# A change to a kernel

A Trainium2 kernel in Tile. Each change is traced through the code before it is run; then its result is given, and at the end why.

## The inputs

The reference program's inputs, by name, type and shape:

~~~text
x: float32 [64, 64, 256]
cond_1024: float32 [64, 256]
L0_cond_conv_b: float32 [256]
L0_cond_Wp: float32 [256, 128]
L0_cond_bp: float32 [128]
L0_cond_Ws: float32 [256, 64]
L0_cond_bs: float32 [64]
L0_cond_A_log: float32 [64]
L0_cond_dt_log: float32 [64]
L0_cond_Wo: float32 [64, 256]
L0_cond_bo: float32 [256]
L0_attn_query_proj: float32 [16, 16, 256]
L0_attn_key_proj: float32 [16, 16, 256]
L0_attn_value_proj: float32 [16, 64, 256]
L0_attn_output_proj: float32 [256, 16, 64]
L0_cond2_weight: float32 [256, 256]
L0_ffn_norm1_w: float32 [256]
L0_ffn_w1: float32 [1024, 256]
L0_ffn_act_scale: float32 [1]
L0_ffn_act_bias: float32 [1]
L0_ffn_norm2_w: float32 [1024]
L0_ffn_w2: float32 [256, 1024]
L1_cond_Wx: float32 [256, 256]
L1_cond_Wh: float32 [256, 256]
L1_cond_b: float32 [256]
L1_attn_W_in: float32 [256, 1024]
L1_attn_W_conv: float32 [512, 1, 4]
L1_attn_b_conv: float32 [512]
L1_attn_W_xproj: float32 [512, 48]
L1_attn_W_dt: float32 [16, 512]
L1_attn_b_dt: float32 [512]
L1_attn_A_log: float32 [512, 16]
L1_attn_D: float32 [512]
L1_attn_W_out: float32 [512, 256]
L1_cond2_W_router: float32 [8, 512]
L1_cond2_router_bias: float32 [8]
L1_cond2_s_w1: float32 [2, 512, 256]
L1_cond2_s_w3: float32 [2, 512, 256]
L1_cond2_s_w2: float32 [2, 256, 512]
L1_cond2_r_w1: float32 [8, 256, 256]
L1_cond2_r_w2: float32 [8, 256, 256]
L1_ffn_Wg: float32 [8, 256]
L1_ffn_W1: float32 [8, 704, 256]
L1_ffn_W2: float32 [8, 704, 256]
L1_ffn_W3: float32 [8, 256, 704]
~~~

## The kernel

This version passes the check below. Parts that the changes do not touch are left out, as marked.

~~~python
import math
from collections import deque
from contextlib import ExitStack, contextmanager
from itertools import chain, cycle, islice, repeat
from types import SimpleNamespace
import concourse.bass as bass
import concourse.tile as tile
from concourse import mybir
from concourse.bass import ts
from concourse.masks import make_identity
from concourse._compat import with_exitstack
F32 = mybir.dt.float32
# ... lines 13 to 16 left out
AX = mybir.AxisListType
PSUM = bass.MemoryType.PSUM
P = 128
B, L, D = 64, 64, 256
NT = B * L
CH = 512
NCH = NT // CH
KD = D // P
CB = CH // L
# ... lines 26 to 28 left out
def setup(ctx, tc, a):
    nc = tc.nc
    g = SimpleNamespace(nc=nc, tc=tc, a=a)
    const = ctx.enter_context(tc.tile_pool(name="const", bufs=1))
    g.ident = const.tile([P, P], F32, name="ident")
    make_identity(nc, g.ident)
    g.identb = const.tile([P, P], BF16, name="identb")
    make_identity(nc, g.identb)
    g.ones = const.tile([P, 1], F32, name="one")
# ... lines 38 to 46 left out
def banks(g):
    stack = ExitStack()
    g.psum, g.tag = stack.enter_context(g.tc.tile_pool(name="psum", bufs=4, space=PSUM)), None
# ... lines 50 to 52 left out
    before = g.psum
    with g.tc.tile_pool(name="pairs", bufs=2, space=PSUM) as g.psum:
# ... lines 55 to 63 left out
    nc.scalar.activation(t1, t1, AF.Exp, scale=-1.0)
# ... lines 65 to 91 left out
    w.col = pool.tile([P, 5], F32, name="col")
    for h in range(2):
        r = slice(h * N, (h + 1) * N)
        for i, src in enumerate((a["bp"][0:N], a["bp"][N : 2 * N], a["bs"], a["A_log"], a["dt_log"])):
            nc.sync.dma_start(w.col[r, i : i + 1], column(src))
    return w
def conditioned_scan(g, keep, loads, between):
# ... lines 99 to 102 left out
    with tc.tile_pool(name="cv", bufs=1) as cvp:
        cv = cvp.tile([P, B, P], F32, name="cv")
        with tc.tile_pool(name="toeplitz", bufs=1) as tp:
# ... lines 106 to 125 left out
        with tc.tile_pool(name="scan", bufs=1) as sp, tc.tile_pool(name="conv", bufs=2) as cp2:
# ... lines 127 to 165 left out
                t2 = cp2.tile([P, CB, L], F32, name="t2")
# ... lines 167 to 171 left out
def attention_loads(g, pool, raw):
# ... lines 173 to 175 left out
    HK, HV = w.H * w.K, w.H * w.V
    w.raw = raw.tile([P, KD, 2 * HK + HV], F32, name="Wraw")
    for src, n0 in ((a["WqT"], 0), (a["WkT"], HK), (a["WvT"], 2 * HK)):
# ... lines 179 to 187 left out
def attention_weights(g, pool, raw, w):
    nc, a = g.nc, g.a
    HK, HV = w.H * w.K, w.H * w.V
# ... lines 191 to 195 left out
    W, Wo, bo = w.raw, w.Wo, w.bo
    ps = bank(g)
# ... lines 198 to 200 left out
    ps = bank(g)
# ... lines 202 to 204 left out
    ps = bank(g, (P, HV // P, L))
# ... lines 206 to 209 left out
    ps = bank(g)
# ... lines 211 to 214 left out
    some = raw.tile([P, KD + 1], F32, name="some")
    nc.vector.tensor_scalar(some[:, :KD], bo, 0.0, None, ALU.not_equal)
    nc.vector.tensor_reduce(some[:, KD:], some[:, :KD], AX.X, ALU.add)
    ps = bank(g)
# ... lines 219 to 236 left out
def value_weights(g, w, v, out, scale=1.0):
    nc = g.nc
    for i in range(0, w.H // 2, 2):
        ps = bank(g, (P, 2, D), tag="acc")
# ... lines 241 to 250 left out
    rows = p_keys.tile([P, NT // CH, 2, P], F32, name="keys")
# ... lines 252 to 256 left out
        ps = bank(g, (P, 2, 2, P), tag="acc")
# ... lines 258 to 261 left out
    (some,) = nc.values_load_multi_w_load_instructions(wa.any, min_val=0, max_val=D)[1]
    with tc.If(some > 0), tc.tile_pool(name="bias", bufs=1) as kp, pairs_of_banks(g):
# ... lines 264 to 267 left out
        made = iter((lambda: value_weights(g, wa, bv, c, 1.0 / L),))
# ... lines 269 to 279 left out
def project(g, wa, cs2, u, v, part):
    nc = g.nc
    UT = CH // 2
    HK = wa.H * wa.K
# ... lines 284 to 286 left out
    ps = [bank(g, (P, 2, UT)) for _ in range(2)]
# ... lines 288 to 304 left out
def attend(g, wa, cs2, units, keys, M, beside, last):
    nc, tc = g.nc, g.tc
    H = wa.H
    HK = H * wa.K
    UT = CH // 2
# ... lines 310 to 313 left out
    with (
        tc.tile_pool(name="at2", bufs=2) as p2,
        tc.tile_pool(name="at3", bufs=3) as p3,
    ):
# ... lines 318 to 371 left out
        for u in range(NU):
            now, nxt = SimpleNamespace(**vars(units[u % 2])), units[(u + 1) % 2]
            now.o = p2.tile([P, H // 2, 2, UT], F32, name="oT")
# ... lines 375 to 387 left out
        for _ in chain.from_iterable(out):
# ... lines 389 to 407 left out
def ternary(g, pool, w, ones, name):
# ... lines 409 to 412 left out
    def pieces():
# ... lines 414 to 429 left out
    w.w1q, w.m1, one = ternary(g, pool, w.w1, ones, "w1")
    w.w2q, w.m2, two = ternary(g, pool, w.w2, ones, "w2")
# ... lines 432 to 441 left out
        ps = bank(g)
# ... lines 443 to 446 left out
def ffn0(g, w):
# ... lines 448 to 454 left out
    with (
        tc.tile_pool(name="f1", bufs=1) as p1,
        tc.tile_pool(name="f2", bufs=2) as p2,
        tc.tile_pool(name="f3", bufs=3) as p3,
    ):
        w1q, m1, w2q, m2, ys, d = w.w1q, w.m1, w.w2q, w.m2, w.ys, w.d
# ... lines 461 to 570 left out
def rnn(g, w, hs):
    nc = g.nc
    xv = g.xT.rearrange("p k (b t) -> p k b t", t=L)
    TB = 4
    order = lambda ins: g.tc.stamp_issue_order_token(ins.ins, "recurrence")
    def ahead(t0, ps):
        for o in range(KD):
            for k in range(KD):
                ins = nc.tensor.matmul(
# ... lines 580 to 584 left out
                    skip_group_check=True,
# ... lines 586 to 589 left out
    now = banks_()
    for _ in ahead(0, now):
        pass
    for t0 in range(0, L, TB):
        after = banks_()
        pieces = ahead(t0 + TB, after) if t0 + TB < L else iter(())
        for t in range(t0, t0 + TB):
            for k in range(KD):
                prev = hs[:, k, :, t - 1] if t else g.condT[:, k, :]
                for o in range(KD):
                    ins = nc.tensor.matmul(
                        now[o][:, t - t0, :],
# ... lines 602 to 605 left out
                        skip_group_check=True,
                    )
                    order(ins)
            for o in range(KD):
# ... lines 610 to 615 stand in the diff
    w.I = a["m_xproj"].shape[0]
    w.S = a["m_A_log"].shape[1]
    w.R = a["m_W_dt"].shape[0]
    w.NI = w.I // P
    w.Win = pool.tile([P, KD, 2 * w.I], F32, name="Win")
    nc.sync.dma_start(w.Win, a["m_W_in"].rearrange("(k p) n -> p k n", p=P))
    w.Wxp = pool.tile([P, w.NI, w.R + 2 * w.S], F32, name="Wxp")
    nc.sync.dma_start(w.Wxp, a["m_xproj"].rearrange("(k p) n -> p k n", p=P))
    w.Wdt = pool.tile([w.R, w.I], F32, name="Wdt")
    nc.sync.dma_start(w.Wdt, a["m_W_dt"])
    w.Wout = pool.tile([P, w.NI, D], F32, name="mWout")
    nc.sync.dma_start(w.Wout, a["m_W_out"].rearrange("(k p) n -> p k n", p=P))
    w.taps = pool.tile([P, w.NI, 4], F32, name="taps")
    nc.sync.dma_start(w.taps, a["m_conv_w"].rearrange("(k p) n -> p k n", p=P))
# ... lines 630 to 637 stand in the diff
    nc, tc = g.nc, g.tc
    NI, S, R = w.NI, w.S, w.R
# ... lines 640 to 686 stand in the diff
                    nc.tensor.matmul(ps, w.Win[:, k, ts(i, P)], hs2[:, k, tok], start=(k == 0), stop=(k == KD - 1))
                    if k == 0:
                        yield MID
                acc = v.xc[:, i, :]
                nc.scalar.activation(acc, ps, AF.Identity, bias=w.col[:, 0, i : i + 1], scale=w.taps[:, i, 3:4])
                for s in range(1, 4):
                    to = seq(acc)[:, :, s:]
                    nc.vector.scalar_tensor_tensor(
                        to, seq(ps)[:, :, : L - s], w.taps[:, i, 3 - s : 4 - s], to, ALU.mult, ALU.add
                    )
                yield
            nc.scalar.activation(v.xc, v.xc, AF.Silu)
            yield
            ps = one()
            for i in range(NI):
                nc.tensor.matmul(ps[:W, :], w.Wxp[:, i, :], v.xc[:, i, :], start=(i == 0), stop=(i == NI - 1))
                if i < NI - 1:
                    yield MID
            nc.scalar.copy(v.dbc, ps[:W, :])
            v.B = tc.dram_tile((S, CH), F32, name=f"B{c}")
            nc.sync.dma_start(v.B, v.dbc[R : R + S, :])
            r = slice(C0, W)
            nc.scalar.copy(v.parts[32 : 32 + S, :], ps[r, :])
            nc.vector.tensor_sub(ps[r, :], ps[r, :], v.parts[32 : 32 + S, :])
            nc.scalar.copy(v.parts[0:S, :], ps[r, :])
# ... lines 712 to 721 stand in the diff
                    nc.scalar.activation(z[:, i, :], ps, AF.Relu, bias=w.col[:, 1, i0 + i : i0 + i + 1])
# ... lines 723 to 738 stand in the diff
            v.sz.append(sz)
            for i in range(PI):
                ps = one()
                for k in range(KD):
                    nc.tensor.matmul(ps, w.Win[:, k, ts(NI + i0 + i, P)], hs2[:, k, ts(c, CH)], start=(k == 0), stop=(k == KD - 1))
                    if k == 0:
                        yield MID
                nc.scalar.copy(sz[:, i, :], ps)
                if i < PI - 1:
# ... lines 748 to 878 stand in the diff
HR = TR // 2
NHT = NE
EARLY = 8
assert EARLY * TR <= NT - NE * (TR - 1)
def top2_masks(g, pool, sel, rank, n, first_rank):
# ... lines 884 to 887 left out
    rk = rank.unsqueeze(1).to_broadcast([P, n, NE])
    wide = lambda t: t.unsqueeze(2).to_broadcast([P, n, NE])
    for i, to in enumerate((first, second)):
        nc.vector.tensor_reduce(m, sel, AX.X, ALU.max)
        nc.vector.tensor_tensor(to, sel, wide(m), ALU.is_equal)
# ... lines 893 to 915 left out
        rows = NE * chunks * CH
# ... lines 917 to 921 left out
def packed(g):
    nc, tc, a = g.nc, g.tc, g.a
    H = a["moe_r1"].shape[1] // NE
    moe = tc.dram_tile((NE, P, KD * H + H // P * D), F32, name="moe_w")
    HID = a["ffn1_W1"].shape[2]
# ... lines 927 to 929 left out
    ffn1 = tc.dram_tile((NE, P, KD * 2 * HID + (full + 1) * D), F32, name="ffn1_w")
    for e in range(NE):
# ... lines 932 to 942 left out
        src = a["ffn1_W1"][e].rearrange("(k p) n -> p k n", p=P)
        nc.sync.dma_start(w12[:, :, :HID], src)
        src = a["ffn1_W2"][e].rearrange("(k p) n -> p k n", p=P)
# ... lines 946 to 952 left out
class Routing:
    def __init__(self, g, pool, x, name, chunks, lots):
        nc = g.nc
        self.g, self.x, self.name = g, x, name
        self.c0, n = chunks
        self.reg, self.ntl, self.ntt = n * CH, 2 * n * CH // TR, n * TT
        self.sent, self.made = [], []
        self.taken = None
        self.y = g.tc.dram_tile((2 * NT + 2 * TR * (self.ntl + NHT), D), F32, name=f"{name}_y")
        tile = lambda shape, dt, n: pool.tile(shape, dt, name=f"{name}_{n}")
        self.before = tile([P, P], BF16, "before")
        self.ones = tile([P, P], BF16, "onesb")
        nc.gpsimd.memset(self.ones, 1.0)
        nc.gpsimd.affine_select(
            out=self.before, in_=self.ones, compare_op=ALU.is_gt, fill=0.0, base=0, pattern=[[1, P]], channel_multiplier=-1
        )
        self.region = tile([P, NE], F32, "region")
        self.rank = tile([P, NE], F32, "rank")
        for e in range(NE):
            nc.gpsimd.memset(self.region[:, e : e + 1], float(e * self.reg))
            nc.gpsimd.memset(self.rank[:, e : e + 1], float(NE - e))
        self.number = tile([P, self.ntt], F32, "number")
        nc.gpsimd.iota(
            self.number, [[2 * P, self.ntt]], base=0, channel_multiplier=2, allow_small_or_imprecise_dtypes=True
        )
        self.seen = tile([P, NE], F32, "seen")
        nc.gpsimd.memset(self.seen, 0.0)
        self.goes_on = {}
        for n in lots:
            t = self.goes_on[n] = tile([P, NE, n], F32, f"goes_on{n}")
            nc.gpsimd.memset(t, 1.0)
            nc.gpsimd.memset(t[:, :, 0:1], 0.0)
        self.row = tile([P, 2, self.ntt], mybir.dt.int32, "row")
    def choose(self, t0, sel, tags, work):
# ... lines 987 to 995 left out
        upto = work.tile([P, NE, n], F32, name="upto")
        flat = lambda t: t.rearrange("p e t -> p (e t)")
        by = lambda t: t.rearrange("p t e -> p e t")
# ... lines 999 to 1005 left out
        ps = bank(self.g, (P, n, NE))
        nc.tensor.matmul(ps, self.before, both, start=True, stop=False)
        nc.tensor.matmul(ps, self.ones, front, start=False, stop=True)
        at = work.tile([P, n, NE], F32, name="at")
        nc.vector.tensor_tensor(at, ps, wide(self.region), ALU.add)
        rowf = work.tile([P, 2, n], F32, name="rowf")
        for j in range(2):
            to = work.tile([P, n, NE], F32, name="to")
# ... lines 1014 to 1028 left out
    def send(self, c, rows):
        c -= self.c0
        for t in range(TT):
            for j in range(2):
                to = self.row[:, j, c * TT + t : c * TT + t + 1]
                i = self.g.nc.gpsimd.indirect_dma_start(
                    out=self.x, out_offset=bass.IndirectOffsetOnAxis(ap=to, axis=0), in_=rows[:, t, :], in_offset=None
                )
                self.free(i.ins, "in", self.sent)
            yield
    def read(self, out, row, n, sent=None):
# ... lines 1040 to 1042 left out
        self.after(i.ins, sent or self.sent)
    def give(self, to, y):
        i = self.g.nc.gpsimd.indirect_dma_start(
            out=self.y, out_offset=bass.IndirectOffsetOnAxis(ap=to, axis=0), in_=y, in_offset=None
        )
        self.free(i.ins, "out", self.made)
    def fetch(self, c, rows):
        c -= self.c0
        src = self.y[c * 2 * CH : (c + 1) * 2 * CH, :].rearrange("(t p j) d -> p t j d", p=P, j=2)
        i = self.g.nc.sync.dma_start(rows, src)
        self.after(i.ins, self.made)
    def listed(self, work, out, parts):
        nc = self.g.nc
# ... lines 1056 to 1062 stand in the diff
            nc.gpsimd.iota(e, [[0, n], [1, NE]], base=0, channel_multiplier=0, allow_small_or_imprecise_dtypes=True)
            nc.vector.tensor_tensor(inside, i, tall(lo), ALU.is_ge)
            nc.vector.tensor_tensor(t, i, tall(hi), ALU.is_lt)
            nc.vector.tensor_mul(inside, inside, t)
            nc.vector.tensor_mul(e, e, inside)
            nc.vector.tensor_tensor(i, i, tall(lo), ALU.subtract)
            nc.vector.tensor_scalar(i, i, float(rows), None, ALU.mult)
            nc.vector.tensor_tensor(i, i, tall(row), ALU.add)
# ... lines 1071 to 1077 stand in the diff
        nc.vector.tensor_scalar(rank, lists[:, 0, :], -1.0, float(NE), ALU.mult, ALU.add)
        nc.vector.tensor_copy(table, lists)
    def tables(self, pool, n, name):
        return (
            pool.tile([P, 2, n], mybir.dt.int32, name=f"{self.name}_{name}"),
            pool.tile([P, n], F32, name=f"{self.name}_{name}_rank"),
        )
    def counts(self, work):
        nc = self.g.nc
        ps = bank(self.g, (P, NE))
        total = work.tile([P, NE], BF16, name="total")
        nc.vector.tensor_copy(total, self.seen)
        nc.tensor.matmul(ps, self.ones, total, start=True, stop=True)
# ... lines 1091 to 1095 left out
    def ends(self, work, count, name):
        nc = self.g.nc
        one = work.tile([P, NE], F32, name=f"one{name}")
# ... lines 1099 to 1103 left out
    def early(self, pool):
# ... lines 1105 to 1107 left out
        with self.g.tc.tile_pool(name=f"{self.name}_table0", bufs=1) as work:
# ... lines 1109 to 1121 left out
    def tiles(self, pool):
        nc = self.g.nc
        ntl = self.ntl - (EARLY if self.taken is not None else 0)
        out = self.tables(pool, ntl + NHT, "tiles")
        with self.g.tc.tile_pool(name=f"{self.name}_table", bufs=1) as work:
            n, first_t = self.counts(work)
            col = lambda name: work.tile([P, NE], F32, name=name)
            nk = self.reg // TR
            unit = work.tile([P, NE, 2, nk], F32, name="unit")
# ... lines 1131 to 1156 left out
def scores(g, work, W, x, bias=None, one=False):
    nc = g.nc
    ps = bank(g)
# ... lines 1160 to 1175 left out
class Experts:
    def __init__(self, g, pools, packed):
        self.g, self.packed = g, packed
        self.p2, self.p3, self.py, self.pw = pools
    def run(self, sections):
# ... lines 1181 to 1196 left out
        def turn(v):
            S = v.S
# ... lines 1199 to 1204 left out
            pick = self.p2.tile([P, TR // P, 2], F32, name="pick")[:, :S]
            nc.vector.tensor_scalar(pick[:, :, 0], v.x[:, :, RANK], v.rank, None, ALU.is_equal)
            nc.vector.tensor_scalar(pick[:, :, 1], v.x[:, :, RANK], v.rank, None, ALU.not_equal)
            v.to = self.py.tile([P, TR // P], mybir.dt.int32, name="to")[:, :S]
            at = self.p2.tile([P, TR // P], F32, name="at")[:, :S]
# ... lines 1210 to 1215 left out
        def down(v):
            y = self.py.tile([P, TR // P, D], F32, name="gy")
            po = [bank(g, (P, D), tag="acc") for _ in range(v.S)]
            parts = [self.parts(v, s) for s in range(v.S)]
# ... lines 1220 to 1234 left out
        tiles = order()
        ahead = deque()
# ... lines 1237 to 1240 left out
        for _ in range(self.AHEAD):
# ... lines 1242 to 1244 left out
        while ahead:
            yield TILE
            now = ahead.popleft()
# ... lines 1248 to 1254 left out
def in_order(tc, ap, engines, most):
    ins, values = tc.nc.values_load_multi_w_load_instructions(
# ... lines 1257 to 1265 left out
class Gelu(Experts):
    AHEAD = 4
    def weights(self, v, w):
# ... lines 1269 to 1274 left out
        ps = bank(self.g, (P, n, TR))[:, :, : v.rows]
# ... lines 1276 to 1281 left out
    def parts(self, v, s):
        return [(v.h[:, j, ts(s, P)], v.w2[:, j, :]) for j in range(self.H // P)]
class Swiglu(Experts):
    AHEAD = 2
    def weights(self, v, w):
        HID = self.g.a["ffn1_W1"].shape[2]
# ... lines 1288 to 1291 left out
    def up(self, v):
# ... lines 1293 to 1295 left out
        for i in range(full + 1):
# ... lines 1297 to 1306 left out
            else:
# ... lines 1308 to 1312 left out
                for j in range(v.S):
                    nc.vector.tensor_mul(v.h[ts(j, H2), i, ts(j, P)], s[H2:, ts(j, P)], ps[H2:, 0, ts(j, P)])
            yield
    def parts(self, v, s):
        got = [(v.h[:, i, ts(s, P)], v.w3[:, i, :]) for i in range(self.full)]
        r = ts(s, P // 2)
        return got + [(v.h[r, self.full, ts(s, P)], v.w3[r, self.full, :])]
# ... lines 1320 to 1329 stand in the diff
        self.rb = pool.tile([P, NE], F32, name="rbias")
        nc.sync.dma_start(self.rb, a["moe_rb"].partition_broadcast(P))
        for n in ("s1", "s3", "s2"):
            src = a[f"moe_{n}"]
            t = shared.tile([P, src.shape[0] // P, src.shape[1]], F32, name=f"moe_{n}")
            nc.sync.dma_start(t, src.rearrange("(k p) n -> p k n", p=P))
            setattr(self, n, t)
        ps = bank(g)
        for k in range(KD):
            nc.tensor.matmul(ps[:NE, :B], self.Wr[:, KD + k, :], g.condT[:, k, :], start=(k == 0), stop=(k == KD - 1))
        self.cond = pool.tile([NE, B], F32, name="rcond")
        nc.vector.tensor_copy(self.cond, ps[:NE, :B])
# ... lines 1342 to 1360 stand in the diff
        t0 = i * n
        s = work.tile([P, n, NE], F32, name="score")
        nc.scalar.activation(s, self.score[:, t0 : t0 + n, :], AF.Sigmoid)
        sel = work.tile([P, n, NE], F32, name="gsel")
        nc.vector.tensor_tensor(sel, s, self.rb.unsqueeze(1).to_broadcast([P, n, NE]), ALU.add)
        tags = self.tags[:, t0 : t0 + n, :]
        masks = yield from self.routings[i].choose(t0, sel, tags, work)
        yield
        two = work.tile([P, n, 2], F32, name="two")
        for j in range(2):
            mine = work.tile([P, n, NE], F32, name="mine")
            nc.vector.tensor_mul(mine, s, masks[j])
            nc.vector.tensor_reduce(two[:, :, j], mine, AX.X, ALU.add)
        den = work.tile([P, n], F32, name="den")
        big = work.tile([P, n], F32, name="big")
        nc.vector.tensor_add(den, two[:, :, 0], two[:, :, 1])
        nc.gpsimd.tensor_scalar(big, den, 1e-9, 0.25, ALU.is_gt, ALU.mult)
        nc.gpsimd.tensor_scalar(den, den, 1e-9, None, ALU.add)
        nc.vector.reciprocal(den, den)
        nc.vector.tensor_mul(den, den, big)
        nc.gpsimd.tensor_scalar(big, big, -0.5, 0.125, ALU.mult, ALU.add)
        wide = lambda t: t.unsqueeze(2).to_broadcast([P, n, 2])
# ... lines 1383 to 1394 stand in the diff
            ps = bank(g, (P, 2, D))
            for t in range(2):
                for k in range(KD):
                    nc.tensor.transpose(ps[:, t, ts(k, P)], x[:, k, ts(half * 2 + t, P)], g.ident)
# ... lines 1399 to 1406 stand in the diff
            xu = x[:, :, ts(u, UT)]
            h = work.tile([P, NS, UT], F32, name="sh")
            for w in (self.s1, self.s3):
                for i in range(NS):
                    if i % 2 == 0:
                        ps = bank(g, (P, 2, UT))
                    for k in range(KD):
                        nc.tensor.matmul(ps[:, i % 2, :], w[:, k, ts(i, P)], xu[:, k, :], start=(k == 0), stop=(k == KD - 1))
                    if i % 2:
                        to = h[:, i - 1 : i + 1, :]
                        if w is self.s1:
                            nc.scalar.copy(to, ps)
                        else:
                            up = work.tile([P, 2, UT], F32, name="up")
                            nc.scalar.copy(up, ps)
                            nc.gpsimd.tensor_mul(to, to, up)
                    yield
                if w is self.s1:
                    nc.scalar.activation(h, h, AF.Silu)
                    yield
            ps = bank(g, (P, 2, D))
            for t in range(2):
                for i in range(NS):
                    nc.tensor.matmul(ps[:, t, :], h[:, i, ts(t, P)], self.s2[:, i, :], start=(i == 0), stop=(i == NS - 1))
                    if i % 2 and (t, i) != (1, NS - 1):
                        yield
            rows = work.tile([P, 2, D], F32, name="up")
            nc.scalar.mul(rows, ps, 0.125)
# ... lines 1435 to 1447 stand in the diff
        self.routings[c // MLOT].fetch(c, got)
        return got
    def combine(self, rows, got):
        for j in range(2):
            self.g.nc.vector.tensor_add(rows, rows, got[:, :, j, :])
class Gate:
    def __init__(self, g, pool, x):
        nc = g.nc
        self.g = g
        self.Wg = pool.tile([P, KD, NE], F32, name="Wg")
        nc.sync.dma_start(self.Wg, g.a["ffn1_WgT"].rearrange("(k p) n -> p k n", p=P))
        self.routing = Routing(g, pool, x, "ffn1", (0, NCH), [self.LOT * TT])
        self.score = pool.tile([P, NTT, NE], F32, name="gscore")
        self.rows = {}
        self.sends = deque()
# ... lines 1463 to 1474 left out
        self.rows[c] = rows
# ... lines 1476 to 1478 left out
    def lot(self, i, work):
# ... lines 1480 to 1483 left out
        nc.scalar.copy(sel, s)
        tags = work.tile([P, n, RW - D], F32, name="gtags")
        masks = yield from self.routing.choose(i * n, sel, tags, work)
        for j in range(2):
            mine = work.tile([P, n, NE], F32, name="mine")
            nc.vector.tensor_mul(mine, s, masks[j])
            nc.vector.tensor_reduce(tags[:, :, WT - D + j], mine, AX.X, ALU.add)
        yield
        for c in range(i * self.LOT, (i + 1) * self.LOT):
# ... lines 1493 to 1499 stand in the diff
        at = 0
        for mark in tiles:
            n -= mark is TILE
            if n == 0:
                break
            at += 1
            for pieces, many in beside:
                some(pieces, int(at * many) - int((at - 1) * many))
    with ExitStack() as ctx:
        pool = lambda name, bufs: ctx.enter_context(tc.tile_pool(name=name, bufs=bufs))
        p1 = pool("e1", 1)
        gate = Gate(g, p1, x)
        first, q2, q3, qy = pool("qw", Gelu.AHEAD + 1), pool("q2", 2), pool("q3", 2), pool("qy", 6)
        moe0, moe1 = mix.routings
        n = moe0.ntl
        tables1 = []
        tiles = Gelu(g, (q2, q3, qy, first), weights[0]).run(
            [(moe0, lambda: mix.tables, n, NHT, None), (moe1, lambda: tables1[0], n, NHT, None)]
# ... lines 1518 to 1524 stand in the diff
        tiles_on(tiles, n - Gelu.AHEAD + 1, (others, 0.6), (shared, 0.8))
        some(others, None)
        some(shared, None)
        tables1.append(moe1.tiles(p1))
        close()
        pw, p2, p3, py = pool("gw", Swiglu.AHEAD + 1), pool("g2", 2), pool("g3", 3), pool("gy", 4)
        pg, close_pg = scoped(tc, "gate", side="right")
        pg2, close_pg2 = scoped(tc, "gate2", side="right", bufs=2)
        def gates(chunks):
            got = {}
            def fetch(c):
                rows = pg.tile([P, TT, RW], F32, name=f"x2_{c % MLOT}")
                got[c] = rows, mix.fetch(c, rows[:, :, :D], pg2)
            fetch(chunks[0])
            for _ in range(4):
                yield
            for c in chunks:
                if c + 1 in chunks:
                    fetch(c + 1)
                    yield
                rows, routed = got.pop(c)
                mix.combine(rows[:, :, :D], routed)
                yield from gate.chunk(c, rows, pg, pg2)
# ... lines 1548 to 1557 left out
        others = gates(range(MLOT))
# ... lines 1559 to 1565 left out
        others = gates(range(MLOT, NCH))
# ... lines 1567 to 1581 left out
        for c in range(NCH):
# ... lines 1583 to 1585 left out
            for k in range(KD):
                po = bank(g, tag="acc")
                for t in range(TT):
                    for j in range(2):
                        nc.tensor.matmul(
# ... lines 1591 to 1595 left out
                            is_transpose=True,
                            skip_group_check=True,
# ... lines 1598 to 1604 left out
    return stack.enter_context(tc.tile_pool(name=name, bufs=bufs, **kw)), stack.close
@with_exitstack
def tile_adaln_attn_ffn_d2(ctx: ExitStack, tc: tile.TileContext, a: dict, out: bass.AP):
# ... lines 1608 to 1628 left out
    rows = regions(g, p_fill)
    weights = packed(g)
# ... lines 1631 to 1636 left out
    p_mix, close_mix = scoped(tc, "w_mix", side="right")
    p_shared, close_shared = scoped(tc, "w_shared", side="right")
    p_mamba, close_mamba = scoped(tc, "w_mamba", side="right")
    w_mamba = mamba_weights(g, p_mamba)
    p_hs, close_hs = scoped(tc, "hs", side="right")
    hs = p_hs.tile([P, KD, B, L], F32, name="hs")
# ... lines 1643 to 1657 stand in the diff
def layout(np, i):
    def T(v):
        return np.swapaxes(v, -1, -2)
    x, cond = i["x"], i["cond_1024"]
# ... lines 1662 to 1721 left out
~~~

## The check

Each version is built for the chip and then run in the instruction-level simulator with its race detector on. The run must end, and the outputs must be finite and agree with the reference within bounds. A version can fail by a data race, a semaphore race, a deadlock, NaN or inf, wrong values, a read of memory that it has not written, or a refusal by the build. The simulator fills memory that was never written with NaN and refuses most reads of bytes that still belong to an earlier tile. Tile gives a tile its slot at its first write; tiles of one tag take their slots in the order in which the code first writes them, while other ready work may be reordered; a deadlock over slots is found when the kernel is built.

## Change 1, to the kernel above

~~~diff
--- before.py
+++ after.py
@@ -610,6 +610,8 @@
                 nc.scalar.activation(hs[:, o, :, t], now[o][:, t - t0, :], AF.Tanh, bias=w.b[:, o : o + 1])
             next(pieces, None)
         now = after
+QN = 4
+QC = P // QN
 def mamba_weights(g, pool):
     nc, a = g.nc, g.a
     w = SimpleNamespace()
@@ -630,8 +632,6 @@
     w.col = pool.tile([P, 3, w.NI], F32, name="mcol")
     for i, n in enumerate(("m_conv_b", "m_b_dt", "m_D")):
         nc.sync.dma_start(w.col[:, i, :], a[n].rearrange("(k p) -> p k", p=P))
-    w.A = pool.tile([P, w.NI, w.S], F32, name="A")
-    nc.sync.dma_start(w.A, a["m_A_log"].rearrange("(k p) n -> p k n", p=P))
     return w
 MID, END = "mid", "end"
 def mamba(g, w, hs, beside):
@@ -640,47 +640,63 @@
     W = R + 2 * S
     C0 = R + S
     assert C0 % 32 == 0 and S <= 32
-    NB = 2
     PI = 2
-    STEPS = NI // PI * S
-    LEFT = 40
+    NG = P // QC
+    NM = S // QN
+    STEPS = NI * NM
+    LEFT = 42
     BESIDE = 56
     BESIDE_LAST = 72
-    nc.scalar.activation(w.A, w.A, AF.Exp)
-    nc.vector.tensor_scalar(w.A, w.A, -1.0, None, ALU.mult)
     hs2 = hs.rearrange("p k b t -> p k (b t)")
     seq = lambda t: t.rearrange("p (b l) -> p b l", l=L)
     with (
         tc.tile_pool(name="m1", bufs=1) as p1,
         tc.tile_pool(name="m2", bufs=2) as p2,
         tc.tile_pool(name="m3", bufs=3) as p3,
-        tc.tile_pool(name="m5", bufs=5) as p5,
         tc.tile_pool(name="mps", bufs=1, space=PSUM) as pp,
     ):
-        tags = cycle(("mp", "yp0", "yp1", "cb"))
+        ng = w.I // QC
+        every = p3.tile([P, ng, S], F32, name="hb")
+        src = g.a["m_A_log"]
+        nc.sync.dma_start(
+            every.rearrange("(n c) g s -> n c g s", c=QC),
+            bass.AP(src.tensor, src.offset, [[0, QN], [S, QC], [QC * S, ng], [1, S]]),
+        )
+        A = p1.tile([P, ng, NM], F32, name="A")
+        for n in range(QN):
+            r = ts(n, QC)
+            nc.vector.tensor_copy(A[r], every[r].rearrange("p g (m n) -> p g n m", n=QN)[:, :, n, :])
+        nc.scalar.activation(A, A, AF.Exp)
+        nc.vector.tensor_scalar(A, A, -1.0, None, ALU.mult)
+        tags = cycle(("mp", "yp", "cb"))
         one = lambda: pp.tile([P, CH], F32, tag=next(tags), name="mp")
         g.psum, g.tag = pp, "mq"
-        dAs = [pp.tile([P, CB, L], F32, name=f"dA{i}") for i in range(3)]
+        dAs = [pp.tile([P, NG // 2, CB, L], F32, name=f"dA{i}") for i in range(2)]
         for t in dAs:
-            nc.vector.memset(t[:, :, 0:1], 0.0)
+            nc.vector.memset(t[:, :, :, 0:1], 0.0)
         rows = 2 * 32 + S
         parts = [p1.tile([rows, CH], BF16, name=f"parts{i}") for i in range(2)]
         for t in parts:
             nc.gpsimd.memset(t, 0.0)
-        unit = p1.tile([P, 2], F32, name="unit")
-        for i in range(2):
-            nc.gpsimd.memset(unit[:, i : i + 1], 1.0 - 2.0 * i)
-        pick = p1.tile([rows, S], BF16, name="pick")
+        unit = p1.tile([P, 1], F32, name="unit")
+        nc.gpsimd.memset(unit, 1.0)
+        pick = p1.tile([rows, NM, QN, QC], BF16, name="pick")
         nc.gpsimd.memset(pick, 0.0)
         for i in range(3):
             r = slice(i * 32, i * 32 + S)
-            nc.vector.tensor_copy(pick[r, :], g.identb[r, r])
+            nc.vector.tensor_copy(
+                pick[r].rearrange("s m n c -> s (m n) c"), g.identb[r, r].unsqueeze(2).to_broadcast([S, S, QC])
+            )
+        total = p1.tile([P, QC], F32, name="total")
+        nc.vector.tensor_reduce(total, g.ident.rearrange("p (n c) -> p c n", c=QC), AX.X, ALU.add)
         def head(c, v):
             tok = ts(c, CH)
             v.xc = p2.tile([P, NI, CH], F32, name="xc")
-            v.delta, v.dx, v.sz = [], [], []
-            v.dbc = p2.tile([W, CH], F32, name="dbc")
+            v.sz = []
+            v.dbc = p1.tile([W, CH], F32, name="dbc")
             v.parts = parts[c % 2]
+            v.delta, v.dx = (tc.dram_tile((NI * P, CH), F32, name=f"{n}{c}") for n in ("delta", "dx"))
+            v.made = 0
             for i in range(NI):
                 ps = one()
                 for k in range(KD):
@@ -712,10 +728,7 @@
             nc.vector.tensor_sub(v.parts[64 : 64 + S, :], ps[r, :], v.parts[0:S, :])
             yield
             for i0 in range(0, NI, PI):
-                z, u = (p3.tile([P, PI, CH], F32, name=n) for n in ("delta", "dx"))
-                v.delta.append(z)
-                v.dx.append(u)
-                t2 = p1.tile([P, PI, CH], F32, name="t2")
+                z, u, t2 = (p1.tile([P, PI, CH], F32, name=n) for n in ("delta", "dx", "t2"))
                 for i in range(PI):
                     ps = one()
                     nc.tensor.matmul(ps, w.Wdt[:, ts(i0 + i, P)], v.dbc[:R, :], start=True, stop=True)
@@ -723,16 +736,18 @@
                     nc.scalar.activation(u[:, i, :], ps, AF.Abs, bias=w.col[:, 1, i0 + i : i0 + i + 1])
                     yield
                 nc.scalar.activation(u, u, AF.Exp, scale=-1.0)
-                nc.scalar.activation(t2, u, AF.Identity, bias=unit[:, 0:1])
+                nc.scalar.activation(t2, u, AF.Ln, bias=unit)
                 for i in range(PI):
                     ps = one()
-                    nc.scalar.activation(ps, t2[:, i, :], AF.Identity, bias=unit[:, 1:2])
-                    nc.vector.tensor_sub(u[:, i, :], ps, u[:, i, :])
+                    nc.scalar.activation(ps, u[:, i, :], AF.Identity, bias=unit)
+                    nc.vector.scalar_tensor_tensor(u[:, i, :], ps, 1.0, u[:, i, :], ALU.subtract, ALU.subtract)
                     yield
-                nc.scalar.activation(t2, t2, AF.Ln)
                 nc.gpsimd.tensor_add(z, z, t2)
                 nc.gpsimd.tensor_sub(z, z, u)
                 nc.gpsimd.tensor_mul(u, z, v.xc[:, i0 : i0 + PI, :])
+                for to, t in ((v.delta, z), (v.dx, u)):
+                    nc.sync.dma_start(to[i0 * P : (i0 + PI) * P, :].rearrange("(i p) t -> p i t", p=P), t)
+                v.made += PI
                 yield
         def gates(c, v, i0):
             sz = p2.tile([P, PI, CH], F32, name="sz")
@@ -748,131 +763,155 @@
                     yield
             nc.scalar.activation(sz, sz, AF.Silu)
             yield
-        def spread_b(v, n):
-            t = p2.tile([P, NB, CH], F32, name="Bn")
-            nc.sync.dma_start(t, v.B[n : n + NB, :].partition_broadcast(P))
+        def spread_b(v, m):
+            t = p1.tile([P, CH], F32, name=f"B{m}")
+            src = v.B[m * QN : (m + 1) * QN, :]
+            nc.sync.dma_start(
+                t.rearrange("(n c) t -> n c t", c=QC), src.unsqueeze(1).to_broadcast([QN, QC, CH])
+            )
             return t
-        def spread_c(v, n):
+        def spread_c(v, m):
             t = pp.tile([P, CH], F32, name="cb")
-            nc.tensor.matmul(t, pick[:, n : n + 1].to_broadcast([rows, P]), v.parts, start=True, stop=True)
+            nc.tensor.matmul(t, pick[:, m].rearrange("s n c -> s (n c)"), v.parts, start=True, stop=True)
             return t
-        def finish(c, v, i0, yT):
-            for i in range(PI):
-                ps = one()
-                for t in range(CH // P):
-                    nc.tensor.transpose(ps[:, ts(t, P)], yT[i][:, t, :], g.ident)
-                y = v.xc[:, i0 + i, :]
-                nc.vector.scalar_tensor_tensor(y, y, w.col[:, 2, i0 + i : i0 + i + 1], ps, ALU.mult, ALU.add)
-                nc.gpsimd.tensor_mul(y, y, v.sz[i0 // PI][:, i, :])
+        def spread(b):
+            c, q = divmod(b, NI)
+            v = vs[c]
+            assert v.made > q
+            got = SimpleNamespace()
+            for n, src in (("delta", v.delta), ("dx", v.dx)):
+                t = p2.tile([P, NG, CH], F32, name=f"{n}4")
+                src = src[q * P : (q + 1) * P, :].rearrange("(g c) t -> c g t", c=QC)
+                nc.sync.dma_start(
+                    t.rearrange("(n c) g t -> n c g t", c=QC), src.unsqueeze(0).to_broadcast([QN, QC, NG, CH])
+                )
+                setattr(got, n, t)
+            blocks[b] = got
+        def finish(c, v, q, yp):
+            y = v.xc[:, q, :]
+            nc.vector.scalar_tensor_tensor(y, y, w.col[:, 2, q : q + 1], yp, ALU.mult, ALU.add)
+        def gated(c, v):
+            for p in range(NI // PI):
+                y = v.xc[:, p * PI : (p + 1) * PI, :]
+                nc.gpsimd.tensor_mul(y, y, v.sz[p])
                 yield
         def project(c, v):
             nonlocal others
-            x = p2.tile([P, KD, CH], F32, name="x")
+            x = hs2[:, :, ts(c, CH)]
             nc.sync.dma_start(x, g.x[:, :, ts(c, CH)])
-            to = x if c + 1 < NCH else hs2[:, :, :CH]
-            yield
+            yield from gated(c, v)
             for k in range(KD):
                 ps = one()
                 for i in range(NI):
                     nc.tensor.matmul(ps, w.Wout[:, i, ts(k, P)], v.xc[:, i, :], start=(i == 0), stop=(i == NI - 1))
                     if i % 2 and i < NI - 1:
                         yield MID
-                nc.vector.tensor_add(to[:, k, :], x[:, k, :], ps)
+                nc.vector.tensor_add(x[:, k, :], x[:, k, :], ps)
                 yield
-            nc.sync.dma_start(g.x[:, :, ts(c, CH)], to)
+            nc.sync.dma_start(g.x[:, :, ts(c, CH)], x)
             if c + 1 < NCH:
                 for _ in others:
                     pass
-                others = beside(c, x)
+                others = beside(c)
         vs = [SimpleNamespace() for _ in range(NCH)]
-        hbs, decays = {}, {}
-        Bn = None
+        blocks, hbs, cbs = {}, {}, {}
+        def where(s):
+            c, j = divmod(s, STEPS)
+            return c, *divmod(j, NM)
         def inputs(s):
-            nonlocal Bn
-            c, j = divmod(s, STEPS)
-            p, n = divmod(j, S)
-            if n % NB == 0:
-                Bn = spread_b(vs[c], n)
-            hb = hbs[s] = p5.tile([P, PI, CH], F32, name="hb")
-            nc.gpsimd.tensor_mul(hb, vs[c].dx[p], Bn[:, n % NB, :].unsqueeze(1).to_broadcast([P, PI, CH]))
-        def decay(s):
-            c, j = divmod(s, STEPS)
-            p, n = divmod(j, S)
-            decays[s] = [dAs[(s * PI + i) % len(dAs)] for i in range(PI)]
-            for i in range(PI):
+            c, q, m = where(s)
+            hb = hbs[s] = p3.tile([P, NG, CH], F32, name="hb")
+            for p in range(NG // 2):
+                two = slice(p * 2, p * 2 + 2)
+                nc.gpsimd.tensor_mul(
+                    hb[:, two, :], blocks[s // NM].dx[:, two, :], vs[c].Bs[m].unsqueeze(1).to_broadcast([P, 2, CH])
+                )
+        def decay(s, p):
+            c, q, m = where(s)
+            for i in range(2):
+                gr = p * 2 + i
                 nc.scalar.activation(
-                    decays[s][i][:, :, 1:],
-                    seq(vs[c].delta[p][:, i, :])[:, :, 1:],
+                    dAs[p][:, i, :, 1:],
+                    seq(blocks[s // NM].delta[:, gr, :])[:, :, 1:],
                     AF.Exp,
-                    scale=w.A[:, p * PI + i, n : n + 1],
+                    scale=A[:, q * NG + gr, m : m + 1],
                 )
         for _ in head(0, vs[0]):
             pass
         tags = repeat("mp")
         AHEAD = 2
         LAST = NCH * STEPS
+        vs[0].Bs = [spread_b(vs[0], m) for m in range(NM)]
+        spread(0)
         for s in range(AHEAD):
             inputs(s)
-        decay(0)
+        for p in range(2):
+            decay(0, p)
         cb = spread_c(vs[0], 0)
         urgent, pieces, others = iter(()), iter(()), iter(())
         mid = None
+        state = lambda ins: tc.stamp_issue_order_token(ins.ins, "state")
+        def some(upto):
+            nonlocal left, mid
+            while left < upto:
+                left += 1
+                got = next(pieces, None) if mid else next(urgent, END)
+                if got is END:
+                    got = next(pieces, None)
+                mid = got
         for s in range(LAST):
-            c, j = divmod(s, STEPS)
-            p, n = divmod(j, S)
+            c, q, m = where(s)
+            j = s % STEPS
             now = vs[c]
             if j == 0:
                 ahead = head(c + 1, vs[c + 1]) if c + 1 < NCH else iter(())
-                pieces = chain(pieces, gates(c, now, 0), islice(ahead, 2 * NI + 1), gates(c, now, PI), ahead)
+                pieces = chain(pieces, ahead, gates(c, now, 0), gates(c, now, PI))
                 left = 0
-            if n == 0:
-                yp = [pp.tile([P, CH // P, P], F32, name=f"yp{i}") for i in range(PI)]
-            hb, dA = hbs.pop(s), decays.pop(s)
-            for i in range(PI):
-                h = hb[:, i, :]
-                ins = nc.vector.tensor_tensor_scan(h, dA[i].rearrange("p b l -> p (b l)"), h, 0.0, ALU.mult, ALU.add)
-                tc.stamp_issue_order_token(ins.ins, "state")
-            ins = nc.vector.tensor_tensor(hb, hb, cb.unsqueeze(1).to_broadcast([P, PI, CH]), ALU.mult)
-            tc.stamp_issue_order_token(ins.ins, "state")
+            if m == 0:
+                yp = pp.tile([P, CH], F32, name="yp")
+                b = s // NM + 1
+                if b < NCH * NI:
+                    v = vs[b // NI]
+                    while getattr(v, "made", 0) <= b % NI:
+                        some(left + 1)
+                    spread(b)
+            hb = hbs.pop(s)
+            flat = lambda t: t.rearrange("p g t -> p (g t)")
+            for p in range(2):
+                h = flat(hb[:, p * 2 : p * 2 + 2, :])
+                state(nc.vector.tensor_tensor_scan(h, dAs[p].rearrange("p i b l -> p (i b l)"), h, 0.0, ALU.mult, ALU.add))
+                if s + 1 < LAST and (s + 1) // NM in blocks:
+                    decay(s + 1, p)
+                if p == 0:
+                    some((2 * j + 1) * LEFT // (2 * (STEPS - 1)))
+            state(nc.vector.tensor_tensor(hb, hb, cb.unsqueeze(1).to_broadcast([P, NG, CH]), ALU.mult))
             if j + AHEAD == STEPS:
                 for _ in chain(urgent, pieces):
                     pass
                 mid = None
             if s + AHEAD < LAST:
                 inputs(s + AHEAD)
+                ci, qi, mi = where(s + AHEAD)
+                if qi == NI - 1 and ci + 1 < NCH:
+                    v = vs[ci + 1]
+                    while not hasattr(v, "B"):
+                        some(left + 1)
+                    v.Bs = getattr(v, "Bs", []) + [spread_b(v, mi)]
             if s + 1 < LAST:
-                decay(s + 1)
-                cb = spread_c(vs[(s + 1) // STEPS], (s + 1) % S)
-            for i in range(PI):
-                for t in range(CH // P):
-                    nc.tensor.matmul(
-                        yp[i][:, t, :],
-                        hb[:, i, ts(t, P)],
-                        g.ident,
-                        start=(n == 0 and t == 0),
-                        stop=(n == S - 1 and t == CH // P - 1),
-                        is_transpose=True,
-                        skip_group_check=True,
-                    )
-            if n == S - 1:
-                yT = [p1.tile([P, CH // P, P], F32, name=f"yT{i}") for i in range(PI)]
-                for i in range(PI):
-                    nc.scalar.copy(yT[i], yp[i])
-                urgent = chain(urgent, finish(c, now, p * PI, yT))
+                cn, _, mn = where(s + 1)
+                cb = spread_c(vs[cn], mn)
+            for i in range(NG):
+                nc.tensor.matmul(yp[ts(i, QC), :], total, hb[:, i, :], start=(m == 0), stop=(m == NM - 1))
+            if m == NM - 1:
+                finish(c, now, q, yp)
                 if j == STEPS - 1:
                     urgent = chain(urgent, project(c, now))
-            while left < (j + 1) * LEFT // (STEPS - AHEAD):
-                left += 1
-                got = next(pieces, None) if mid else next(urgent, END)
-                if got is END:
-                    got = next(pieces, None)
-                mid = got
+            some((2 * j + 2) * LEFT // (2 * (STEPS - 1)))
             most = BESIDE if c + 1 < NCH else BESIDE_LAST
             for _ in range((j + 1) * most // STEPS - j * most // STEPS):
                 next(others, None)
         for _ in chain(urgent, others):
             pass
-    return hs2[:, :, :CH]
 NE = 8
 TT = CH // P
 TR = 256
@@ -1056,7 +1095,7 @@
         table, rank = out
         lists = work.tile([P, *table.shape[1:]], F32, name="tilesf")
         for at, n, rows, lo, hi, row in parts:
-            big = lambda name: work.tile([P, n, NE], F32, name=f"{name}{n}")
+            big = lambda name: work.tile([P, n, NE], F32, name=name)
             tall = lambda t: t.unsqueeze(1).to_broadcast([P, n, NE])
             i, e, inside, t = big("i"), big("e"), big("inside"), big("t")
             nc.gpsimd.iota(i, [[1, n], [0, NE]], base=0, channel_multiplier=0, allow_small_or_imprecise_dtypes=True)
@@ -1071,7 +1110,7 @@
             nc.vector.tensor_mul(i, i, inside)
             nc.vector.tensor_reduce(lists[:, 0, at : at + n], e, AX.X, ALU.add)
             nc.vector.tensor_reduce(lists[:, 1, at : at + n], i, AX.X, ALU.add)
-            spare = work.tile([P, n], F32, name=f"spare{n}")
+            spare = work.tile([P, n], F32, name="spare")
             nc.vector.tensor_reduce(spare, inside, AX.X, ALU.add)
             nc.vector.tensor_scalar(spare, spare, -float(NE * self.reg), float(NE * self.reg), ALU.mult, ALU.add)
             nc.vector.tensor_add(lists[:, 1, at : at + n], lists[:, 1, at : at + n], spare)
@@ -1320,10 +1359,11 @@
 MLOT = NCH // 2
 class Mixture:
     SENDS = {4: (0,), 5: (1,), 6: (2, 3)}
-    def __init__(self, g, pool, shared, x):
+    def __init__(self, g, pool, shared, x, kept):
         nc, a = g.nc, g.a
         self.g = g
         self.pool = pool
+        self.x = kept
         self.routings = [Routing(g, pool, x[n], n, (i * MLOT, MLOT), [TT * MLOT]) for i, n in enumerate(("moe0", "moe1"))]
         self.Wr = pool.tile([P, 2 * KD, NE], F32, name="Wr")
         nc.sync.dma_start(self.Wr, a["moe_WrT"].rearrange("(k p) n -> p k n", p=P))
@@ -1342,19 +1382,20 @@
         self.score = pool.tile([P, NTT, NE], F32, name="rscore")
         self.tags = pool.tile([P, NTT, RW - D], F32, name="rtags")
         self.made = g.tc.dram_tile((NT, D), F32, name="shared_rows")
-    def beside(self, c, x, work):
+    def beside(self, c, work):
         g = self.g
+        x = self.x[:, :, ts(c, CH)]
         pt = yield from scores(g, work, self.Wr[:, :KD, :], x, self.cond[:, ts(c, CB)], one=True)
         g.nc.scalar.copy(self.score[:, ts(c, TT), :], pt)
         yield
         if c == MLOT - 1:
             yield from self.choose(0, work)
         for i in self.SENDS.get(c, ()):
-            yield from self.send(i, work, work)
+            yield from self.send(i, work)
         if c == NCH - 2:
             self.tables = self.routings[0].tiles(self.pool)
             yield
-        yield from self.shared(c, x, work)
+        yield from self.shared(c, work)
     def choose(self, i, work):
         nc = self.g.nc
         n = TT * MLOT
@@ -1383,12 +1424,9 @@
         nc.vector.tensor_tensor(two, two, wide(den), ALU.mult)
         nc.vector.tensor_tensor(tags[:, :, WT - D : WT - D + 2], two, wide(big), ALU.add)
         yield
-    def send(self, c, work, pool, x=None):
+    def send(self, c, pool):
         g, nc = self.g, self.g.nc
-        if x is None:
-            x = work.tile([P, KD, CH], F32, name="xr")
-            nc.sync.dma_start(x, g.x[:, :, ts(c, CH)])
-            yield
+        x = self.x[:, :, ts(c, CH)]
         rows = pool.tile([P, TT, RW], F32, name="rows")
         nc.gpsimd.tensor_copy(rows[:, :, D:], self.tags[:, ts(c, TT), :])
         for half in range(2):
@@ -1399,8 +1437,9 @@
             nc.scalar.copy(rows[:, ts(half, 2), :D], ps)
             yield
         yield from self.routings[c // MLOT].send(c, rows)
-    def shared(self, c, x, work):
+    def shared(self, c, work):
         g, nc = self.g, self.g.nc
+        x = self.x[:, :, ts(c, CH)]
         NS = self.s1.shape[2] // P
         UT = CH // 2
         for u in range(2):
@@ -1435,13 +1474,14 @@
             to = self.made[c * CH + u * UT : c * CH + (u + 1) * UT, :]
             nc.sync.dma_start(to.rearrange("(t p) d -> p t d", p=P), rows)
             yield
-    def rest(self, x, work, pool):
+    def rest(self, work, pool):
+        x = self.x[:, :, (NCH - 1) * CH :]
         pt = yield from scores(self.g, work, self.Wr[:, :KD, :], x, self.cond[:, (NCH - 1) * CB :])
         self.g.nc.scalar.copy(self.score[:, (NCH - 1) * TT :, :], pt)
         yield
         yield from self.choose(1, work)
         for c in range(MLOT, NCH):
-            yield from self.send(c, work, pool, x if c == NCH - 1 else None)
+            yield from self.send(c, pool)
     def fetch(self, c, rows, work):
         self.g.nc.sync.dma_start(rows, self.made[ts(c, CH), :].rearrange("(t p) d -> p t d", p=P))
         got = work.tile([P, TT, 2, D], F32, name="rows2")
@@ -1493,7 +1533,7 @@
             rows = self.rows.pop(c)
             nc.scalar.copy(rows[:, :, D:], tags[:, ts(c % self.LOT, TT), :])
             self.sends.append(self.routing.send(c, rows))
-def mixtures(g, mix, x, weights, out, last, work, close):
+def mixtures(g, mix, x, weights, out, work, close):
     nc, tc = g.nc, g.tc
     some = lambda pieces, n: deque(islice(pieces, n), 0)
     def tiles_on(tiles, n, *beside):
@@ -1518,7 +1558,7 @@
         )
         n += NHT
         next(tiles)
-        others, shared = mix.rest(last, work, q3), mix.shared(NCH - 1, last, work)
+        others, shared = mix.rest(work, q3), mix.shared(NCH - 1, work)
         for _ in range(5):
             some(others, 1)
             some(shared, 3)
@@ -1643,15 +1683,15 @@
     rnn(g, w_rnn, hs)
     close_mid()
     close_x()
-    mix = Mixture(g, p_mix, p_shared, rows)
+    mix = Mixture(g, p_mix, p_shared, rows, hs.rearrange("p k b t -> p k (b t)"))
     close_banks()
     work, close_work = scoped(tc, "beside", side="right")
-    last = mamba(g, w_mamba, hs, lambda c, x: mix.beside(c, x, work))
+    mamba(g, w_mamba, hs, lambda c: mix.beside(c, work))
     close_banks = banks(g)
     def close():
         for one in (close_work, close_hs, close_mamba, close_shared):
             one()
-    mixtures(g, mix, rows["ffn1"], weights, out, last, work, close)
+    mixtures(g, mix, rows["ffn1"], weights, out, work, close)
     close_banks()
     close_mix()
     close_fill()
~~~

### Trace

**Step 1. Inventory, in diff order.**
- `QN = 4`, `QC = 32`: partitions become 4 states × 32 channels. `w.A` and its DMA leave `mamba_weights`.
- Setup: `every` (tag `hb`), `A`, tag cycle `mp, yp, cb`, two `dAs` of `[P, 2, 8, 64]`, `unit`, `pick`, `total`.
- `head`: `dbc`, `delta`, `dx` and `t2` go to bufs=1; delta and dx go to DRAM tiles; `v.made` counts them. Softplus is rewritten.
- `spread_b`, `spread_c`, `spread`, `finish`, `gated`, `project`: B in tags `B0..`, blocks in `delta4`/`dx4` (bufs=2), y in one bank `yp`; `project` writes into `hs2`.
- Main loop: new `some`, new order of `pieces`, forced advances, matmuls into quadrants of `yp`.
- `listed`: tags lose their `{n}`. `Mixture`: x comes from `hs` through `self.x`. `mixtures` loses `last`.

**Step 2. PSUM space.** A `dA` tile is 2·8·64·4 = 4096 bytes, or two banks; two tags make four. `mp`, `yp`, `cb` and `mq` take one each. Total: 8 of 8 banks, which fits.

**Step 3. Layout of state and channel.** Is the reduction consistent? `A[r]` takes `(m n)` at index n, so partition n·32+c holds state 4m+n. `spread` repeats each channel group over n, and `spread_b` repeats each B row over c. `pick` holds `identb[r, r]` repeated over c, so `spread_c` delivers C of state 4m+n on partition n·32+c. `total[p, c]` is 1 where p % 32 = c, so the matmul into `yp[ts(i, QC), :]` sums the four n for channel 32i+c. The values match.

**Step 4. Four groups in one bank.** Does `start=(m == 0)` on group i erase group i−1? The Trainium skill's PSUM page says that a clear covers the bank on the written 32-partition quadrants only. The outputs start at 0, 32, 64 and 96, so each group owns its quadrant.

**Step 5. Decay and scan.** Scan p of step s reads `dAs[p]`; `decay(s + 1, p)` then rewrites it, an order that Tile tracks. Column 0 of each sequence was set by `memset(t[:, :, :, 0:1], 0.0)`, and the decay writes only `1:`, so the flattened scan restarts properly across both groups. Each Vector instruction here has one PSUM tensor input.

**Step 6. Blocks and B.** At m = 0 of block b, `spread(b + 1)` reuses the slot of block b−1, whose last decay and inputs were already emitted. `inputs(s + 2)` at m = NM−2 needs b+1, which is present. `B{m}` is rewritten right after its last use at `qi == NI - 1`, and the list is appended in m order. `v.B` and its DMA are issued in one segment of `head`, so `hasattr(v, "B")` implies that a write precedes the read.

**Step 7. Partition-split DMA views.** `t.rearrange("(n c) t -> n c t", c=QC)` puts a whole-partition step in a second dimension of an SBUF destination. The skill's DMA page warns that such a pattern builds but mis-addresses on silicon. Whether lowering merges or splits it here is not visible in the printed lines. This remains a possible fault, not a settled one.

**Step 8. Softplus.** u = exp(−|x|), `t2` = ln(u+1), and ps = u+1; the scalar_tensor_tensor gives (ps−1)−u, the rounding correction. z + t2 − u has the same meaning as before. `t2` no longer rounds first, but Ln takes its bias in one fused step with a single rounding, leaving at most a tiny difference.

**Step 9. Slot order between `project` and `head`.** The old code began the pieces with `gates(c, now, 0)`; the new line is `pieces = chain(pieces, ahead, gates(c, now, 0), gates(c, now, PI))`. Does `head` now meet `project` at a bad place? NI is 4: two `gates` calls of PI = 2 fill the `v.sz[p]` read for p in `range(NI // PI)`. S = 16 is taken for the counts, so NM = 4 and STEPS = 16.

Chunk 0, j = 14: `urgent` and `pieces` are drained. At j = 15, after the matmuls, `urgent` becomes `project(0)`. The last `some` has upto 16·42//15 = 44 against 43 already reached, hence one call: the x DMA and the first `gated` multiply. A larger `left` would only reduce this.

Chunk 1, j = 0: `pieces` starts with `head(2)`, and `left` = 0. The bounds are 1 and 2. Call 1 takes the second `gated` multiply. Call 2 enters k = 0: `ps = one()` (call it A, tag `mp`), matmuls i = 0 and 1, then `yield MID`, because i = 1 is below NI−1 = 3.

j = 1: upto is 3·42//30 = 4, so two calls. `got = next(pieces, None) if mid else ...`: a MID from `project` sends the next call to `pieces`. `head(2)` therefore makes tile B (`mp`), issues its k = 0 matmul and yields MID. The following call, again on `pieces`, issues k = 1 and then `nc.scalar.activation(acc, ps, ...)`, with `acc = v.xc[:, i, :]`, and yields None. Later calls finish A, then start project's k = 1 with tile C (`mp`).

**Step 10. Can these slots be granted?** `mp` lives in `pp`, with bufs=1, and `tags = repeat("mp")` holds throughout the loop. First-write order is A, B, C. A completes freely: its remaining matmuls and add do not need B.

B then gets the bank. Its release needs the activation that reads B and writes `xc` of chunk 2. `v.xc = p2.tile(...)` has two slots: chunks 0 and 1 hold them. Chunk 2's first write needs chunk 0's xc released. That tile is still read by `project(0)` at k = 1, `nc.tensor.matmul(ps, w.Wout[:, i, ts(k, P)], v.xc[:, i, :], ...)`, whose output is C. C waits for B.

The cycle is B → xc(2) → xc(0) → C → B. Could reordering escape it? C may not be first-written before B within the tag, and no other bank serves either. Chunk 1's xc cannot be released sooner, since its `finish` and `project` come later. The cycle closes on every schedule.

Step 9's counts use S = 16, but the order A, B, C does not depend on pace: urgent calls come first until MID, and pieces follow MID. Only a project past its first MID, and past the call on `pieces` that follows it, before j = 0 would avoid it, and one call after creation does not get that far.

**Step 11. Why the old order did not meet it.** After a MID it drew from `gates`, whose consumer writes `sz`; the old `finish`, chained ahead of `project`, had read the earlier `sz` already. The printed reordering is what exposes xc.

**Step 12. Remaining hunks.** In `listed`, tags without `{n}` share a slot sized to the largest tile, and the parts run one after another. `self.x` is read in `beside(c)`, created after `project` wrote `hs2` for c. `hs` stays open until `close`, after `mix.rest`. `sz` has two slots, and `project(c)` reads both before the later `gates(c+1)` in code.

**Step 13. Weighing.** The slot cycle is certain and is found while the kernel is built, ahead of any value comparison. The partition-split DMA of step 7 is only possible. The forecast is a deadlock over `mp` and `xc` in the second chunk.

Verdict before the run: it deadlocks (chance of passing: 8 in 100).

### Result

The version deadlocked.

~~~text
DeadlockException: Deadlock detected!
Tile i_11454 (needed by I-11458, InstIota from kernel.py::1101) is waiting for a slot of tag 'i' (without tag= or offset=, a tile's tag is its name) of pool 'moe0_table' (bufs=1); all of that tag's slots are held by i_11434.
Tile e_11455 (needed by I-11459, InstIota from kernel.py::1102) is waiting for a slot of tag 'e' (without tag= or offset=, a tile's tag is its name) of pool 'moe0_table' (bufs=1); all of that tag's slots are held by e_11435.
Tile mp_7583 (needed by I-7584, InstMatmult from kernel.py::806) is waiting for a slot of tag 'mp' (without tag= or offset=, a tile's tag is its name) of pool 'mps' (bufs=1); all of that tag's slots are held by mp_7557.
Tile xc_7553 (needed by I-7560, InstActivation from kernel.py::707) is waiting for a slot of tag 'xc' (without tag= or offset=, a tile's tag is its name) of pool 'm2' (bufs=2); all of that tag's slots are held by xc_7005, xc_7130.
If the tiles on a line above must be live at the same time, raise bufs= for their tag or give some of them another tag.
  line 1758, in kernel: with tile.TileContext(nc) as tc:
~~~

## Trying a fix

Steps 9 and 10 found it: `mp_7583` at line 806 is C, `mp_7557` B, `xc_7553` at line 707 chunk 2's `xc`, and `xc_7005` and `xc_7130` the held pair. The `i` and `e` waits lie downstream. The repair feeds `project` pieces free of `xc`.

~~~diff
--- before.py
+++ after.py
@@ -866,5 +866,5 @@
             if j == 0:
                 ahead = head(c + 1, vs[c + 1]) if c + 1 < NCH else iter(())
-                pieces = chain(pieces, ahead, gates(c, now, 0), gates(c, now, PI))
+                pieces = chain(pieces, gates(c, now, 0), ahead, gates(c, now, PI))
                 left = 0
             if m == 0:
~~~

`project` yields MID once per k, so twice; the two tiles of `gates(c, now, 0)` fill exactly those gaps, writing `sz` slots whose readers in `gated` came earlier. `head` then starts after `project`, when the old `xc` can be released. Later `head` progress is still forced by the `made` and `B` loops. The remaining risk is a value fault that the deadlock hid, chiefly step 7's partition-split DMA, which the simulator may treat either way. Chance of passing: 85 in 100.

The patched version was refused by the build.

~~~text
ValueError: Unable to balance aps with more than 3 dims for APs hb_6979 and in_m_A_log_dram with shapes [4, 512, 1, 16] and [4, 32, 16, 16]; aps [[8192, 4], [16, 512], [1, 1], [1, 16]] and [[0, 4], [16, 32], [512, 16], [1, 16]]
  Generated at kernel.py:661
  line 1758, in kernel: with tile.TileContext(nc) as tc:
~~~

### A second try, on top of the first

The first fault is gone: no slot wait remains, and a refusal it hid now shows. The message names line 661, the DMA into `every`. Its source `[[0, 4], [16, 32], [512, 16], [1, 16]]` has four dimensions and none merge: 4 × 0 is not 16, 32 · 16 = 512 is the group step but c stands outside g, and 16 · 1 is not 512. The limit is three. The destination merges c and g into `[16, 512]`, which does not help. `spread` has the same shape, `[QN, QC, NG, CH]` with steps 0, 512, 16384 and 1. The repair issues one DMA for each n, leaving three dimensions. `spread_b` fits the limit, but splitting it likewise removes step 7's partition step in a second dimension.

~~~diff
--- before.py
+++ after.py
@@ -658,9 +658,7 @@
         ng = w.I // QC
         every = p3.tile([P, ng, S], F32, name="hb")
-        src = g.a["m_A_log"]
-        nc.sync.dma_start(
-            every.rearrange("(n c) g s -> n c g s", c=QC),
-            bass.AP(src.tensor, src.offset, [[0, QN], [S, QC], [QC * S, ng], [1, S]]),
-        )
+        src = g.a["m_A_log"].rearrange("(g c) s -> c g s", c=QC)
+        for n in range(QN):
+            nc.sync.dma_start(every[ts(n, QC)], src)
         A = p1.tile([P, ng, NM], F32, name="A")
         for n in range(QN):
@@ -766,8 +764,7 @@
         def spread_b(v, m):
             t = p1.tile([P, CH], F32, name=f"B{m}")
-            src = v.B[m * QN : (m + 1) * QN, :]
-            nc.sync.dma_start(
-                t.rearrange("(n c) t -> n c t", c=QC), src.unsqueeze(1).to_broadcast([QN, QC, CH])
-            )
+            for n in range(QN):
+                src = v.B[m * QN + n : m * QN + n + 1, :]
+                nc.sync.dma_start(t[ts(n, QC), :], src.to_broadcast([QC, CH]))
             return t
         def spread_c(v, m):
@@ -783,7 +780,6 @@
                 t = p2.tile([P, NG, CH], F32, name=f"{n}4")
                 src = src[q * P : (q + 1) * P, :].rearrange("(g c) t -> c g t", c=QC)
-                nc.sync.dma_start(
-                    t.rearrange("(n c) g t -> n c g t", c=QC), src.unsqueeze(0).to_broadcast([QN, QC, NG, CH])
-                )
+                for i in range(QN):
+                    nc.sync.dma_start(t[ts(i, QC)], src)
                 setattr(got, n, t)
             blocks[b] = got
~~~

Each DMA now has at most three dimensions, and each destination is one block of 32 partitions whose first dimension steps one row, as in the other loads. The data placed are the same: channel 32g+c on every partition n·32+c, and row 4m+n of `B`. Tile makes each reader wait for the writes of what it reads. New risks are the broadcast of a one-row DRAM slice and value faults that no run has yet reached. Chance of passing: 79 in 100.

The patched version passed the check.

The pass bears out both causes, which lie in the build; the patched version was not run on a chip. The patch cures the faults and keeps the rest of the change, giving up `ahead` as first in `pieces` and the single DMAs into `every`, in `spread_b` and in `spread`. "4 × 0 is not 16" tests the wrong pair: a merge needs the outer step 0 to equal 32 · 16 = 512. The refusal names only the DMA into `every`; that `spread` would meet it too rests on the count of its dimensions. Splitting `spread_b` was not tested alone, so its need is unproven.

## Why change 1 failed

Slots are granted at first write, in code order within a tag, by the check's text. Before the change, `gates(c, now, 0)` stood first and gave `project` pieces whose `sz` readers came earlier in code; the patch restores that.

The refusal that followed has its rule in its own message: access patterns with more than three dimensions cannot be balanced, and no two dimensions of this source merge. Repeating a channel-by-group block with step 0 adds the fourth.

On a chip. The build stops while the instructions are being ordered, so no program exists and nothing reaches a chip.

The trace in hindsight. Step 10 decided the first fault, on step 9's order. With its assumed values, 16·42//15 = 44, 3·42//30 = 4 and one call after `project` is created all recount correctly. S = 16 was assumed and NI = 4 inferred; the refusal's source shape `[4, 32, 16, 16]` bears out both, since its last count is S and `ng` = 16 groups of 32 give `w.I` = 512. The deadlock message does not name the chunks. A slip that does not bear on the verdict is in step 1, which lists `t2` among the tiles that go to bufs=1; it already came from `p1`.

The trace missed the second fault. Step 7 looked at DMAs of this kind, quoting the view in `spread_b`, but asked only where the partitions land, and did not count the dimensions of their sources. The build refused the one into `every` for that count. Whether the partition step would have gone wrong stays open; the patched version has no such step in those three places.

To carry over. When generators that share a tag are interleaved or reordered, list that tag's tiles in code order and check that no holder's release waits, directly or through other slots, on an instruction that needs a later tile of the same tag which is itself waiting for that holder's slot. For each new DMA, also count the dimensions that remain after merging on both sides.
